# Tail of the peaked path: final head-mean and residual add moved from GpSimd to the Vector engine, with two `s1` buffers and a peeled first Vector trip

A Trainium2 kernel in raw Bass, reviewed for correctness before it was run.

## The reference

~~~python
import numpy as np
import jax
import jax.numpy as jnp
def _softmax(x, axis=-1):
    return jax.nn.softmax(x, axis=axis)
def _gelu(x):
    return jax.nn.gelu(x, approximate=True)
def _silu(x):
    return jax.nn.silu(x)
def _sigmoid(x):
    return jax.nn.sigmoid(x)
def _layernorm(x, axis=-1, eps=1e-5):
    m = jnp.mean(x, axis=axis, keepdims=True)
    v = jnp.var(x, axis=axis, keepdims=True)
    return (x - m) / jnp.sqrt(v + eps)
def _scatter_add(tgt, idx, src, axis=0):
    return tgt.at[idx].add(src)
def _segment_sum(src, seg, n):
    return jax.ops.segment_sum(src, seg, n)
kernel_name = 'mk_adj_preln_d1_adj_128_a03a24'
def setup_inputs(seed: int = 0):
    np.random.seed(seed)
    _w = jnp.asarray
    def _rec_inputs():
        import jax
        import jax.numpy as jnp
        _gk = jax.random.key(seed)
        x = -0.000929 + 1 * jax.random.normal(jax.random.fold_in(_gk, 1), (8192, 128), jnp.float32)
        _a = jax.random.bernoulli(jax.random.fold_in(_gk, 2), 0.000976562, (8192, 8192))
        _a = jnp.logical_or(_a, jnp.eye(8192, dtype=bool))
        _af = _a.astype(jnp.float32)
        _af = _af * jax.random.uniform(jax.random.fold_in(_gk, 3), (8192, 8192), jnp.float32, 0.05, 1e+09)
        adj = _af
        return x, adj
    x, adj = _rec_inputs()
    def _L0_gnn_setup():
        import jax, jax.numpy as jnp
        import numpy as np
        N, F_IN, F_OUT, H = (8192, 128, 128, 4)
        NEG = -1000000000.0
        key = jax.random.key(seed)
        k1, k2, k3, k4, k5 = jax.random.split(key, 5)
        x = jax.random.normal(k1, (N, F_IN), dtype=jnp.float32)
        edge = jax.random.uniform(k2, (N, N)) < 0.05
        mask = jnp.where(edge, 0.0, NEG).astype(jnp.float32)
        def xavier(k, shape, fan_in, fan_out):
            lim = float(np.sqrt(6.0 / (fan_in + fan_out)))
            return jax.random.uniform(k, shape, minval=-lim, maxval=lim, dtype=jnp.float32)
        W = xavier(k3, (H, F_IN, F_OUT), F_IN, F_OUT)
        a_src = xavier(k4, (H, F_OUT), F_OUT, 1)
        a_tgt = xavier(k5, (H, F_OUT), F_OUT, 1)
        return {'x': x, 'mask': mask, 'W': W, 'a_src': a_src, 'a_tgt': a_tgt}
    _L0_gnn_all = _L0_gnn_setup()
    _L0_gnn_in = {k: v for k, v in _L0_gnn_all.items() if k in ('W', 'a_src', 'a_tgt', )}
    del _L0_gnn_all
    return {
        "x": x,
        "adj": adj,
        "L0_gnn_W": _L0_gnn_in["W"],
        "L0_gnn_a_src": _L0_gnn_in["a_src"],
        "L0_gnn_a_tgt": _L0_gnn_in["a_tgt"],
    }
def reference(x, adj, L0_gnn_W, L0_gnn_a_src, L0_gnn_a_tgt):
    import jax
    import jax.numpy as jnp
    def _L0_gnn_ref(x, mask, W, a_src, a_tgt):
        import jax, jax.numpy as jnp
        import numpy as np
        N, F_IN, F_OUT, H = (8192, 128, 128, 4)
        NEG = -1000000000.0
        proj = jnp.einsum('nf,hfo->hno', x, W)
        s_src = jnp.einsum('hno,ho->hn', proj, a_src)
        s_tgt = jnp.einsum('hno,ho->hn', proj, a_tgt)
        scores = jax.nn.leaky_relu(s_src[:, :, None] + s_tgt[:, None, :], negative_slope=0.2)
        attn = jax.nn.softmax(mask[None, :, :] + scores, axis=1)
        vals = jnp.einsum('hij,hjo->hio', attn, proj)
        vals = vals + x[None, :, :]
        vals = jax.nn.elu(vals)
        return vals.mean(axis=0)
    h = jnp.maximum(_layernorm(x, axis=-1), 0.0)
    x = x + _L0_gnn_ref(h, adj, L0_gnn_W, L0_gnn_a_src, L0_gnn_a_tgt)
    return x
_drawn_inputs = setup_inputs
def setup_inputs(seed=0):
    import zlib
    import numpy as np
    out = dict(_drawn_inputs(seed))
    spreads = {}
    factors = {}
    for name, (base, spread) in spreads.items():
        noise = np.random.default_rng([zlib.crc32(name.encode()), seed]).standard_normal(out[name].shape)
        drawn = base * np.exp(spread * noise) if base else spread * noise
        out[name] = jnp.asarray(drawn.astype(out[name].dtype))
    for name, factor in factors.items():
        out[name] = (out[name] * factor).astype(out[name].dtype)
    return out
~~~

## The kernel before

This version passed the check below.

~~~python
from contextlib import ExitStack
import concourse.bass as bass
from concourse import mybir
P = 128
F32 = mybir.dt.float32
F16 = mybir.dt.float16
FP8 = mybir.dt.float8e5
I32 = mybir.dt.int32
ALU = mybir.AluOpType
ACT = mybir.ActivationFunctionType
AX = mybir.AxisListType
EPS = 1e-5
SLOPE = 0.2
KAPPA = 2.0 ** -5
GAP = 16.5 / KAPPA
UNDERFLOW = 105.0
ROUNDING = 2.0 ** -22
HSCALE = 2.0 ** 12
class Arena:
    def __init__(self, tensor, start=0):
        self.tensor, self.at = tensor, start
    def take(self, dims, dt=F32, size=4):
        count = 1
        for d in dims:
            count *= d
        words = count * size // 4
        assert self.at + words <= self.tensor.shape[1], (self.at, words)
        v = self.tensor[:, self.at:self.at + words]
        self.at += words
        if size != 4:
            v = v.bitcast(dt)
        names = "abcd"[:len(dims)]
        if len(dims) > 1:
            v = v.rearrange("p (" + " ".join(names) + ") -> p " + " ".join(names),
                            **{n: d for n, d in zip(names, dims)})
        return v
def gat_kernel(nc, x, adj, W, a_src, a_tgt, out):
    N, F = x.shape
    H, _, O = W.shape
    NT = N // P
    CH = 8
    NC = NT // CH
    assert F == P and O == P and H * O == 512 and NT % (2 * CH) == 0
    with ExitStack() as ctx:
        def sb(name, shape, dt=F32):
            return ctx.enter_context(nc.sbuf_tensor(name, shape, dt))
        c = dict(N=N, F=F, H=H, O=O, NT=NT, CH=CH, NC=NC)
        c["w_sb"] = sb("w_sb", [P, H, O])
        c["wst"] = sb("wst", [P, 2 * H])
        c["ident"] = sb("ident", [P, P])
        c["ones"] = sb("ones", [P, P])
        c["mean"] = sb("mean", [P, NT])
        c["rstd"] = sb("rstd", [P, NT])
        c["nmr"] = sb("nmr", [P, NT])
        c["flag"] = sb("flag", [1, 1], I32)
        c["arena"] = sb("arena", [P, 52150])
        c["x_t"] = x.rearrange("(t p) f -> p t f", p=P)
        c["out_t"] = out.rearrange("(t p) f -> p t f", p=P)
        c["adj_t"] = adj.rearrange("(t p) j -> p t j", p=P)
        c["psum"] = [ctx.enter_context(nc.psum_tensor(f"ps{b}", [P, 1024], F32)) for b in range(4)]
        peaked_path(nc, ctx, c, W, a_src, a_tgt)
        dense_path(nc, ctx, c)
def peaked_path(nc, ctx, c, W, a_src, a_tgt):
    F, H, O, NT = (c[k] for k in ("F", "H", "O", "NT"))
    w_sb, wst, ident, ones, mean, rstd, nmr, flag = (
        c[k] for k in ("w_sb", "wst", "ident", "ones", "mean", "rstd", "nmr", "flag"))
    x_t, out_t, adj_t = (c[k] for k in ("x_t", "out_t", "adj_t"))
    NP = 4
    PT = NT // NP
    G = 8
    NG = NT // G
    RT = NT // G
    RC = RT * P
    LAST_MAX = 5
    def sem(name):
        return ctx.enter_context(nc.semaphore(name))
    A = Arena(c["arena"])
    acc = A.take([NT, P])
    h4 = A.take([NT, F])
    units = A.take([G, G, RC], FP8, 1)
    strips = A.take([2, NT, P])
    S0 = A.at - 2 * NT * P
    rowmax = A.take([2, P])
    PARTS = A.at
    parts = A.take([2, G, 2, F], F16, 2)
    cert = A.take([2, G + 1])
    hist = A.take([NT, G + 1])
    cmx = A.take([2])
    small = A.take([4])
    bad = A.take([4])
    tot = A.take([NT])
    wsq = A.take([2 * H])
    flag_f = A.take([1])
    B = Arena(c["arena"])
    a_bc = B.take([2, H, O])
    a_w = B.take([2, H, O])
    L = Arena(c["arena"], PARTS)
    stats = L.take([NT, 6])
    half = L.take([NT])
    var = L.take([NT])
    D = Arena(c["arena"], S0)
    BT = 4
    x_rows = D.take([2, RT, F])
    stage = D.take([2, RC])
    v = D.take([2, BT, H, O])
    e = D.take([2, H, O])
    s2 = D.take([BT, 2, O])
    s1 = D.take([BT, O])
    osb = D.take([2, RT, O])
    turned_ps = [c["psum"][b][:, :].rearrange("p (t i) -> p t i", i=P) for b in range(2)]
    prod_ps = [c["psum"][2 + b] for b in range(2)]
    proj_ps = [c["psum"][b // 2][:, (b % 2) * 512:(b % 2 + 1) * 512] for b in range(4)]
    s_w = sem("weights_landed")
    s_x = [sem(f"x{i}_landed") for i in range(NP)]
    s_ones = sem("ones_set")
    s_ident = sem("ident_set")
    s_set = sem("setup_vector")
    s_sqrt = sem("setup_sqrt")
    s_stat = sem("layernorm_statistics")
    s_pool = sem("layernorm_steps")
    s_acc0 = sem("acc_cleared")
    s_hi = sem("high_parts")
    s_parts = sem("parts_ready")
    f_kept = sem("cert_kept")
    f_in = [sem(f"strip_piece{i}_landed") for i in range(2 * NP)]
    f_turn = sem("range_turned")
    f_exp = sem("range_exped")
    f_max = sem("half_strip_max")
    f_mt = sem("maxima_turned")
    f_mx = sem("column_max")
    f_nb = sem("bias_ready")
    f_prod = sem("range_product")
    f_acc = sem("range_added")
    w_pe = sem("waited_tensor")
    w_act = sem("waited_scalar")
    w_pool = sem("waited_gpsimd")
    t_x = [sem(f"x_rows{b}_landed") for b in range(2)]
    t_p = sem("tail_projected")
    t_v = sem("tail_v")
    t_e = sem("tail_exp")
    t_u = sem("tail_exp_below_one")
    t_m = sem("tail_elu")
    t_s2 = sem("tail_two_heads")
    t_s1 = sem("tail_head_sum")
    t_o = sem("tail_rows")
    t_out = [sem(f"tail_stored{b}") for b in range(2)]
    g_d = sem("check_vector")
    g_n = sem("check_norms")
    g_b = sem("check_turned")
    def unit(parity, k, r):
        return units[:, k, r, :] if parity == 0 else units[:, r, k, :]
    def order(s, r):
        place = LAST_MAX + 1 if r == G else r + (r > LAST_MAX)
        return (1 + (G + 1) * s + place) % 2
    def strips_of(engine, body, before_products=None):
        def group(g, parity, product, strips_here):
            for k in strips_here:
                body(g, parity, k, k % 2, product, k == G - 1 and isinstance(g, int) and g == NG - 1)
        group(0, 0, False, range(G))
        if before_products:
            before_products()
        with engine.Fori(0, (NG - 2) // 2) as gg:
            group(gg * 2 + 1, 1, True, range(G))
            group(gg * 2 + 2, 0, True, range(G))
        group(NG - 1, 1, True, range(G))
    def tail_of(engine, body):
        with engine.Fori(0, G // 2 - 1) as kk:
            body(kk, True)
        body(G // 2 - 1, False)
    CHECKS = 18
    with nc.Block() as block:
        @block.sync
        def _(sp):
            sp.sem_inc(f_turn, 2 * G)
            def strip(s, q):
                for i in range(NP):
                    sp.wait_ge(f_turn, s * G + (i + 1) * (G // NP))
                    sp.dma_start(strips[:, q, i * PT:(i + 1) * PT, :],
                                 adj_t[:, i * PT:(i + 1) * PT, bass.ds(s * P, P)]).then_inc(f_in[q * NP + i], 16)
            strip(0, 0)
            sp.dma_start(w_sb[:, :, :], W.rearrange("h f o -> f h o")).then_inc(s_w, 16)
            sp.dma_start(a_bc[:, 0], a_src.partition_broadcast(P)).then_inc(s_w, 16)
            sp.dma_start(a_bc[:, 1], a_tgt.partition_broadcast(P)).then_inc(s_w, 16)
            for i in range(NP):
                sp.dma_start(h4[:, i * PT:(i + 1) * PT, :], x_t[:, i * PT:(i + 1) * PT, :]).then_inc(s_x[i], 16)
            strip(1, 1)
            with sp.Fori(1, NT // 2) as ss:
                for q in range(2):
                    strip(ss * 2 + q, q)
            sp.wait_ge(f_turn, (NT + 2) * G)
            for q in range(2):
                sp.dma_start(x_rows[:, q], x_t[:, q * RT:(q + 1) * RT, :]).then_inc(t_x[q], 16)
            def tail(kk, more):
                for q in range(2):
                    sp.wait_ge(t_o, (kk * 2 + q + 1) * (RT // BT))
                    if more:
                        sp.dma_start(x_rows[:, q], x_t[:, bass.ds((kk * 2 + q + 2) * RT, RT), :]).then_inc(t_x[q], 16)
                    sp.dma_start(out_t[:, bass.ds((kk * 2 + q) * RT, RT), :], osb[:, q]).then_inc(t_out[q], 16)
            tail_of(sp, tail)
            for q in range(2):
                sp.wait_ge(t_out[q], 16 * (G // 2 + 1))
        @block.gpsimd
        def _(pool):
            pool.sem_inc(t_out[0], 16)
            pool.sem_inc(t_out[1], 16)
            pool.memset(ones[:, :], 1.0).then_inc(s_ones, 1)
            pool.wait_ge(s_ones, 1)
            pool.affine_select(ident[:, :], ones[:, :], pattern=[[-1, P]], compare_op=ALU.is_equal,
                               fill=0.0, base=0, channel_multiplier=1).then_inc(s_ident, 1)
            pool.sem_inc(f_kept, 2)
            pool.wait_ge(s_set, 2)
            pool.memset(acc, 0.0).then_inc(s_acc0, 1)
            halves = [slice(0, NT // 2), slice(NT // 2, NT)]
            def spread(a, half_):
                return a[:, half_].unsqueeze(2).to_broadcast([P, NT // 2, F])
            def layernorm_step(i):
                t = halves[i % 2]
                if i == 0:
                    pool.wait_ge(s_stat, 4)
                if i >= 2:
                    pool.wait_ge(s_pool, i - 1)
                if i < 2:
                    ins = pool.tensor_tensor(h4[:, t, :], h4[:, t, :], spread(rstd, t), ALU.mult)
                elif i < 4:
                    ins = pool.tensor_tensor(h4[:, t, :], h4[:, t, :], spread(nmr, t), ALU.add)
                else:
                    ins = pool.tensor_scalar(h4[:, t, :], h4[:, t, :], 0.0, HSCALE, ALU.max, ALU.mult)
                ins.then_inc(s_pool, 1)
            def split(g, parity):
                rows = h4[:, bass.ds(g * G, G), :]
                pool.tensor_copy(parts[:, parity, :, 0, :], rows).then_inc(s_hi, 1)
                pool.wait_ge(s_hi, g + 1)
                pool.sem_inc(w_pool, 1)
                pool.tensor_tensor(parts[:, parity, :, 1, :], rows, parts[:, parity, :, 0, :],
                                   ALU.subtract).then_inc(s_parts, 1)
            def strip(g, parity, k, q, product, is_last):
                pool.wait_ge(f_exp, (g * G + k + 1) * G + 2)
                pool.tensor_copy(hist[:, g * G + k, :], cert[:, q, :]).then_inc(f_kept, 1)
                if not product and k < 6:
                    layernorm_step(k)
                if k == 6:
                    if not product:
                        pool.wait_ge(s_pool, 6)
                    split(g, parity)
            strips_of(pool, strip)
            def tail(kk, more):
                for b in range(2 * RT // BT):
                    n = kk * (2 * RT // BT) + b
                    q, at = b * BT // RT, b * BT % RT
                    pool.wait_ge(t_m, (n + 1) * BT + 2)
                    pool.tensor_tensor(s2, v[:, b % 2, :, 0:2, :], v[:, b % 2, :, 2:4, :], ALU.add).then_inc(t_s2, 1)
                    pool.wait_ge(t_s2, n + 3)
                    pool.tensor_tensor(s1, s2[:, :, 0, :], s2[:, :, 1, :], ALU.add).then_inc(t_s1, 1)
                    pool.wait_ge(t_s1, 2 * n + 1)
                    pool.sem_inc(w_pool, 1)
                    pool.tensor_scalar(s1, s1, 1.0 / H, None, ALU.mult).then_inc(t_s1, 1)
                    if at == 0:
                        pool.wait_ge(t_x[q], (kk + 1) * 16)
                        pool.wait_ge(t_out[q], (kk + 1) * 16)
                    pool.wait_ge(t_s1, 2 * n + 2)
                    pool.tensor_tensor(osb[:, q, at:at + BT, :], s1, x_rows[:, q, at:at + BT, :],
                                       ALU.add).then_inc(t_o, 1)
            tail_of(pool, tail)
        @block.tensor
        def _(pe):
            def turn_maxima(s, b):
                pe.wait_ge(f_max, s * 2 + 2)
                for hf in range(2):
                    mm = pe.transpose(turned_ps[b][:, hf, :], rowmax[:, hf, :], ident[:, :])
                mm.then_inc(f_mt, 1)
            def product_part(block01, r, parity, out_ps):
                for part in range(2):
                    for n in range(RC // 512):
                        mm = pe.matmul(out_ps[:, n * 512:(n + 1) * 512], parts[:, parity, r, part, :],
                                       block01[:, n * 512:(n + 1) * 512],
                                       start=(r == 0 and part == 0), stop=(r == G - 1 and part == 1))
                return mm
            def strip(g, parity, k, q, product, is_last):
                s = g * G + k
                pe.wait_ge(f_exp, s * G + 1)
                if product and k == 0:
                    pe.wait_ge(s_parts, g)
                if product:
                    pe.wait_ge(f_acc, s - G + 1)
                    pe.sem_inc(w_pe, 1)
                done = 0
                for r in range(G):
                    while product and done < min(G, r + 2):
                        mm = product_part(unit(parity, k, done), done, 1 - parity, prod_ps[q])
                        done += 1
                        if done == G:
                            mm.then_inc(f_prod, 1)
                    if r == 1:
                        pe.wait_ge(f_mx, s + 1)
                        pe.wait_ge(f_exp, s * G + 2)
                    elif r == G - 1 and not is_last:
                        pe.wait_ge(f_mx, s + 2)
                    elif r > LAST_MAX:
                        pe.wait_ge(f_exp, s * G + r + 2 - (r == G - 1))
                    elif r > 1:
                        pe.wait_ge(f_exp, s * G + r + 1)
                    if r % (G // NP) == 0:
                        pe.wait_ge(f_in[q * NP + r // (G // NP)], (s - q) * 8 + 16)
                    for m in range(RT):
                        mm = pe.transpose(turned_ps[order(q, r)][:, m, :], strips[:, q, r * RT + m, :], ident[:, :])
                    mm.then_inc(f_turn, 1)
                    if r == LAST_MAX and not is_last:
                        pe.wait_ge(f_exp, s * G + LAST_MAX + 2)
                        turn_maxima(s + 1, order(q, G))
            def last_product(k, q):
                pe.wait_ge(f_acc, k + NT - G + 1)
                for r in range(G):
                    mm = product_part(unit(0, k, r), r, 1, prod_ps[q])
                mm.then_inc(f_prod, 1)
            def tail(k):
                pe.wait_ge(f_acc, k + NT - G + 3)
                for m in range(RT):
                    pe.wait_ge(t_v, k * RT + m + 1)
                    pe.matmul(proj_ps[m % 4], stage[:, k % 2, m * P:(m + 1) * P],
                              w_sb[:, :, :].rearrange("f h o -> f (h o)"), start=True, stop=True).then_inc(t_p, 1)
                    if k + 2 < G:
                        mm = product_part(unit(0, k + 2, m), m, 1, prod_ps[k % 2])
                        if m == G - 1:
                            mm.then_inc(f_prod, 1)
            pe.wait_ge(s_ident, 1)
            turn_maxima(0, 0)
            strips_of(pe, strip)
            pe.wait_ge(s_parts, NG)
            pe.wait_ge(f_exp, NT * G + 2)
            last_product(0, 0)
            pe.wait_ge(g_d, 1)
            pe.matmul(proj_ps[3][:, 0:2 * H], ones[:, :], wsq[:, :], start=True, stop=True).then_inc(g_n, 1)
            last_product(1, 1)
            pe.wait_ge(g_d, CHECKS - 2)
            pe.transpose(proj_ps[2][0:1, 0:P], bad[:, 0:1], ident[:, :]).then_inc(g_b, 1)
            pe.wait_ge(g_d, CHECKS)
            for k in range(G):
                tail(k)
        @block.scalar
        def _(act):
            def strip(g, parity, k, q, product, is_last):
                s = g * G + k
                act.wait_ge(f_nb, s + 1)
                act.wait_ge(f_kept, s + 1)
                for r in range(G):
                    act.wait_ge(f_turn, s * G + r + 1 + 2 * G)
                    act.sem_inc(w_act, 1)
                    act.activation(unit(parity, k, r), turned_ps[order(q, r)][:, :, :].rearrange("p t i -> p (t i)"),
                                   ACT.Exp, scale=KAPPA, bias=cert[:, q, G:G + 1],
                                   accum_out=cert[:, q, r:r + 1], saturate=False).then_inc(f_exp, 1)
                if not product and k == 0:
                    act.wait_ge(s_set, 4)
                    act.activation(half[:, :], var[:, :], ACT.Sqrt).then_inc(s_sqrt, 1)
            def tail(kk, more):
                for m in range(2 * RT):
                    n = kk * 2 * RT + m
                    act.wait_ge(t_v, n + 5)
                    act.wait_ge(t_m, n + 1)
                    act.activation(e[:, m % 2], v[:, m // BT % 2, m % BT], ACT.Exp).then_inc(t_e, 1)
                    act.wait_ge(t_e, n + 1)
                    act.activation(e[:, m % 2], e[:, m % 2], ACT.Relu, scale=-1.0, bias=1.0).then_inc(t_u, 1)
            act.sem_inc(f_exp, 2)
            strips_of(act, strip)
            tail_of(act, tail)
        @block.vector
        def _(dve):
            def strip_max(s, q, landed):
                for hf in range(2):
                    for i in range(NP // 2):
                        dve.wait_ge(f_in[q * NP + hf * NP // 2 + i], landed)
                    dve.tensor_reduce(rowmax[:, hf, :],
                                      strips[:, q, hf * NT // 2:(hf + 1) * NT // 2, :].rearrange("p t c -> p c t"),
                                      AX.X, ALU.max).then_inc(f_max, 1)
            def column_max(s, b, q):
                dve.wait_ge(f_mt, s + 1)
                dve.tensor_reduce(cmx[:, 0:1], turned_ps[b][:, 0:2, :], AX.XY, ALU.max).then_inc(f_mx, 1)
                dve.wait_ge(f_mx, s + 1)
                dve.wait_ge(f_kept, s + 1)
                dve.tensor_scalar(cert[:, q, G:G + 1], cmx[:, 0:1], -KAPPA, None, ALU.mult).then_inc(f_nb, 1)
            def strip(g, parity, k, q, product, is_last):
                s = g * G + k
                if not is_last:
                    strip_max(s + 1, 1 - q, (s + q) * 8 + 16)
                    column_max(s + 1, order(q, G), 1 - q)
                if not product and k == 0:
                    dve.wait_ge(s_sqrt, 1)
                    dve.reciprocal(rstd[:, :], half).then_inc(s_stat, 1)
                    dve.wait_ge(s_stat, 3)
                    dve.scalar_tensor_tensor(nmr[:, :], mean[:, :], -1.0, rstd[:, :], ALU.mult, ALU.mult).then_inc(s_stat, 1)
                if product:
                    dve.wait_ge(f_prod, s - G + 1)
                    rows = acc[:, k * RT:(k + 1) * RT, :].rearrange("p t i -> p (t i)")
                    dve.scalar_tensor_tensor(rows, prod_ps[q][:, :], 1.0 / HSCALE, rows,
                                             ALU.mult, ALU.add).then_inc(f_acc, 1)
            def last_add(k, q):
                dve.wait_ge(f_prod, k + NT - G + 1)
                dve.scalar_tensor_tensor(stage[:, q, :], prod_ps[q][:, :], 1.0 / HSCALE,
                                         acc[:, bass.ds(k * RT, RT), :].rearrange("p t i -> p (t i)"),
                                         ALU.mult, ALU.add).then_inc(f_acc, 1)
            def tail(kk, more):
                def elu(n, m):
                    dve.wait_ge(t_u, n + 1)
                    tile = v[:, m // BT % 2, m % BT]
                    dve.scalar_tensor_tensor(tile, e[:, m % 2], -1.0, tile, ALU.mult, ALU.max).then_inc(t_m, 1)
                for q in range(2):
                    for mq in range(RT):
                        m = q * RT + mq
                        n = kk * 2 * RT + m
                        dve.wait_ge(t_p, n + 1)
                        if m % BT == 0:
                            dve.wait_ge(t_s2, kk * (2 * RT // BT) + m // BT + 1)
                        dve.scalar_tensor_tensor(v[:, m // BT % 2, m % BT],
                                                 h4[:, n, :].unsqueeze(1).to_broadcast([P, H, O]), 1.0 / HSCALE,
                                                 proj_ps[m % 4].rearrange("p (h o) -> p h o", h=H),
                                                 ALU.mult, ALU.add).then_inc(t_v, 1)
                        if m > 1:
                            elu(n - 2, m - 2)
                    if more:
                        last_add(kk * 2 + q + 2, q)
                for m in range(2 * RT - 2, 2 * RT):
                    elu(kk * 2 * RT + m, m)
            dve.sem_inc(f_acc, 2)
            dve.sem_inc(t_v, 4)
            dve.sem_inc(t_m, 2)
            dve.sem_inc(t_s2, 2)
            strip_max(0, 0, 16)
            column_max(0, 0, 0)
            dve.wait_ge(s_w, 48)
            for k in range(2):
                ins = dve.tensor_tensor(a_w[:, k], w_sb[:, :, :], a_bc[:, k], ALU.mult)
            ins.then_inc(s_set, 1)
            dve.wait_ge(s_set, 1)
            dve.tensor_reduce(wst[:, :].rearrange("p (k h) -> p k h", k=2), a_w, AX.X, ALU.add).then_inc(s_set, 1)
            dve.wait_ge(s_set, 2)
            dve.tensor_tensor(wsq, wst[:, :], wst[:, :], ALU.mult).then_inc(g_d, 1)
            for i in range(NP):
                dve.wait_ge(s_x[i], 16)
                for t in range(i * PT, (i + 1) * PT):
                    ins = dve.bn_stats(stats[:, t, :], h4[:, t, :])
            ins.then_inc(s_set, 1)
            dve.wait_ge(s_set, 3)
            me, qe, mo, qo = (stats[:, :, i] for i in (1, 2, 4, 5))
            dve.tensor_tensor(mean[:, :], me, mo, ALU.add)
            dve.tensor_tensor(half, me, mo, ALU.subtract)
            dve.tensor_tensor(var, qe, qo, ALU.add).then_inc(s_stat, 1)
            dve.wait_ge(s_stat, 1)
            dve.tensor_scalar(mean[:, :], mean[:, :], 0.5, None, ALU.mult)
            dve.tensor_scalar(var, var, 1.0 / F, EPS, ALU.mult, ALU.add)
            dve.scalar_tensor_tensor(half, half, 0.25, half, ALU.mult, ALU.mult).then_inc(s_stat, 1)
            dve.wait_ge(s_stat, 2)
            dve.tensor_tensor(var, var, half, ALU.add).then_inc(s_set, 1)
            strips_of(dve, strip, lambda: dve.wait_ge(s_acc0, 1))
            last_add(0, 0)
            dve.wait_ge(f_kept, NT + 2)
            lim, neg, nrm = small[:, 0:1], small[:, 1:2], small[:, 2:3]
            count = [1]
            def done(ins):
                ins.then_inc(g_d, 1)
                count[0] += 1
                dve.wait_ge(g_d, count[0])
            done(dve.tensor_reduce(tot, hist[:, :, 0:G], AX.X, ALU.add))
            done(dve.tensor_scalar(tot, tot, 1.0, None, ALU.not_equal))
            done(dve.tensor_reduce(bad[:, 1:2], tot, AX.X, ALU.max))
            done(dve.tensor_reduce(lim, hist[:, :, G], AX.X, ALU.max))
            done(dve.tensor_reduce(neg, hist[:, :, G], AX.X, ALU.min))
            done(dve.tensor_scalar(neg, neg, -1.0, None, ALU.mult))
            done(dve.tensor_tensor(lim, lim, neg, ALU.max))
            done(dve.tensor_scalar(lim, lim, -ROUNDING / KAPPA, GAP - UNDERFLOW, ALU.mult, ALU.add))
            done(dve.tensor_scalar(lim, lim, 0.0, None, ALU.max))
            done(dve.tensor_tensor(lim, lim, lim, ALU.mult))
            dve.wait_ge(g_n, 1)
            done(dve.tensor_reduce(nrm, proj_ps[3][:, 0:2 * H], AX.X, ALU.max))
            done(dve.tensor_scalar(nrm, nrm, 4.0 * F * 1.02, None, ALU.mult))
            done(dve.tensor_tensor(nrm, nrm, lim, ALU.is_lt))
            done(dve.tensor_scalar(bad[:, 2:3], nrm, -1.0, 1.0, ALU.mult, ALU.add))
            done(dve.tensor_tensor(bad[:, 0:1], bad[:, 1:2], bad[:, 2:3], ALU.max))
            dve.wait_ge(g_b, 1)
            done(dve.tensor_reduce(flag_f[0:1, 0:1], proj_ps[2][0:1, 0:P], AX.X, ALU.max))
            done(dve.tensor_copy(flag[:, :], flag_f[0:1, 0:1]))
            assert count[0] == CHECKS
            last_add(1, 1)
            tail_of(dve, tail)
def dense_path(nc, ctx, c):
    N, H, O, NT, CH, NC = (c[k] for k in ("N", "H", "O", "NT", "CH", "NC"))
    w_sb, wst, ident, rstd, nmr, flag, x_t, out_t, adj_t = (
        c[k] for k in ("w_sb", "wst", "ident", "rstd", "nmr", "flag", "x_t", "out_t", "adj_t"))
    def sem(name):
        return ctx.enter_context(nc.semaphore(name))
    A = Arena(c["arena"])
    h = A.take([NT, P])
    big = A.take([H * NT * P])
    src_all = big.rearrange("p (h t i) -> p h t i", h=H, t=NT)
    proj = big.rearrange("p (t h o) -> p t h o", t=NT, h=H)
    nat = [A.take([CH * P]) for b in range(2)]
    z = A.take([H, CH, P])
    hc = A.take([P])
    hT = A.take([P])
    w_bc = A.take([H, P])
    src_row = A.take([H, P])
    st = A.take([NT, 2 * H])
    smax = A.take([H])
    nsmax = A.take([NC, H])
    csum = A.take([NC, H])
    nmax = A.take([NT, H])
    rsum = A.take([NT, H])
    xrow = A.take([O])
    fin = A.take([O])
    v = A.take([H, O])
    e = A.take([H, O])
    pT = [c["psum"][b][:, :].rearrange("p (c i) -> p c i", i=P) for b in range(2)]
    pW = c["psum"][2][:, 0:512].rearrange("p (h i) -> p h i", h=H)
    pH = c["psum"][2][:, 512:512 + P]
    pO = c["psum"][3][:, 0:512].rearrange("p (h i) -> p h i", h=H)
    d_h0 = sem("d_x_landed")
    d_h = sem("d_h_ready")
    d_wbc = sem("d_wbc")
    d_hc = sem("d_hc_copied")
    d_hps = sem("d_h_turned")
    d_hT = sem("d_hT_copied")
    d_small = sem("d_small_products")
    d_small_out = sem("d_small_products_read")
    d_nat = [sem(f"d_nat{b}_landed") for b in range(2)]
    d_turn = sem("d_adj_turned")
    d_zfree = sem("d_z_free")
    d_u = sem("d_u")
    d_l = sem("d_lrelu")
    d_z = sem("d_z_masked")
    d_s = sem("d_z_shifted")
    d_u2 = sem("d_step_max")
    d_e = sem("d_exp")
    d_comb = sem("d_combine")
    d_combe = sem("d_combine_exp")
    d_v = sem("d_final_sum")
    d_ve = sem("d_final_exp")
    d_f = sem("d_final_steps")
    d_fin = sem("d_final_ready")
    d_x = sem("d_xrow_landed")
    d_out = sem("d_out_stored")
    S1 = NT * NC
    COMB = 4
    FINAL = 4
    def dense(eng, program):
        go = eng.value_load(flag[0:1, 0:1], min_val=0, max_val=1)
        with eng.If(go > 0):
            program(eng)
    def dense_sync(sp):
        sp.dma_start(h, x_t).then_inc(d_h0, 16)
        sp.sem_inc(d_out, 16)
        with sp.Fori(0, NT) as j:
            with sp.Fori(0, NC // 2) as c:
                for b in range(2):
                    n = j * NC + c * 2 + b
                    sp.wait_ge(d_turn, n + 1)
                    sp.dma_start(nat[b].rearrange("p (c j) -> p c j", c=CH),
                                 adj_t[:, bass.ds((c * 2 + b) * CH, CH), bass.ds(j * P, P)]).then_inc(d_nat[b], 16)
        with sp.Fori(0, NT) as t:
            sp.wait_ge(d_fin, t + 1)
            sp.dma_start(xrow, x_t[:, t, :]).then_inc(d_x, 16)
            with sp.Fori(0, NC // 2) as g:
                for b in range(2):
                    n = t * NC + g * 2 + b + S1
                    sp.wait_ge(d_turn, n + 1)
                    sp.dma_start(nat[b], adj_t[:, t, bass.ds((g * 2 + b) * CH * P, CH * P)]).then_inc(d_nat[b], 16)
            sp.wait_ge(d_fin, t + 2)
            sp.dma_start(out_t[:, t, :], fin).then_inc(d_out, 16)
        sp.wait_ge(d_out, (NT + 1) * 16)
    def dense_tensor(pe):
        def turn_h(k):
            pe.wait_ge(d_hc, k + 1)
            pe.transpose(pH, hc, ident[:, :]).then_inc(d_hps, 1)
            pe.wait_ge(d_hT, k + 1)
        def spread_src():
            for hd in range(H):
                mm = pe.matmul(pW[:, hd, :], w_bc[:, hd, :], hT, start=True, stop=True, skip_group_check=True)
            return mm
        def turn_adj(n, b, cycle):
            pe.wait_ge(d_nat[b], (cycle + 1) * 16)
            pe.wait_ge(d_z, n + 1)
            for c in range(CH):
                mm = pe.transpose(pT[b][:, c, :], nat[b][:, c * P:(c + 1) * P], ident[:, :])
            mm.then_inc(d_turn, 1)
        pe.sem_inc(d_turn, 2)
        pe.wait_ge(d_wbc, 1)
        with pe.Fori(0, NT) as t:
            turn_h(t)
            spread_src()
            pe.matmul(pH[:, 0:2 * H], hT, wst[:, :], start=True, stop=True).then_inc(d_small, 1)
        with pe.Fori(0, NT) as j:
            with pe.Fori(0, NC // 2) as c:
                for b in range(2):
                    turn_adj(j * NC + c * 2 + b, b, j * (NC // 2) + c)
        with pe.Fori(0, NT) as t:
            turn_h(t + NT)
            pe.matmul(pW[:, :, :], hT, w_sb[:, :, :].rearrange("f h o -> f (h o)"),
                      start=True, stop=True).then_inc(d_small, 1)
        with pe.Fori(0, NT) as t:
            turn_h(t + 2 * NT)
            spread_src().then_inc(d_small, 1)
            pe.wait_ge(d_v, t + 1)
            for gg in range(NC // 2):
                for b in range(2):
                    g = gg * 2 + b
                    n = t * NC + g + S1
                    turn_adj(n, b, (t + NT) * (NC // 2) + gg)
                    pe.wait_ge(d_e, t * NC + g + 1)
                    for c in range(CH):
                        for hd in range(H):
                            mm = pe.matmul(pO[:, hd, :], z[:, hd, c, :], proj[:, g * CH + c, hd, :],
                                           start=(g == 0 and c == 0 and hd == 0), stop=(g == NC - 1 and c == CH - 1),
                                           skip_group_check=True)
                    mm.then_inc(d_zfree, 1)
    def dense_scalar(act):
        def copy_h(k, t):
            act.copy(hc, h[:, t, :]).then_inc(d_hc, 1)
            act.wait_ge(d_hps, k + 1)
            act.copy(hT, pH).then_inc(d_hT, 1)
            act.wait_ge(d_small, k + 1)
        act.wait_ge(d_h, NT + 1)
        with act.Fori(0, NT) as t:
            copy_h(t, t)
            act.copy(src_all[:, :, t, :], pW[:, :, :])
            act.copy(st[:, t, :], pH[:, 0:2 * H]).then_inc(d_small_out, 1)
        with act.Fori(0, NT) as j:
            with act.Fori(0, NC) as c:
                n = j * NC + c
                act.wait_ge(d_s, n + 1)
                for hd in range(H):
                    ins = act.activation(z[:, hd], z[:, hd], ACT.Exp, bias=nsmax[:, c, hd:hd + 1],
                                         accum_out=csum[:, c, hd:hd + 1])
                ins.then_inc(d_zfree, 1)
            act.wait_ge(d_comb, j * COMB + 2)
            act.activation(nsmax, nsmax, ACT.Exp).then_inc(d_combe, 1)
        with act.Fori(0, NT) as t:
            copy_h(t + NT, t)
            act.wait_ge(d_comb, NT * COMB + t + 2)
        with act.Fori(0, NT) as t:
            copy_h(t + 2 * NT, t)
            act.copy(src_row[:, :, :], pW[:, :, :]).then_inc(d_small_out, 1)
            with act.Fori(0, NC) as g:
                n = t * NC + g + S1
                act.wait_ge(d_s, n + 1)
                act.activation(z[:, :, :, :], z[:, :, :, :], ACT.Exp).then_inc(d_e, 1)
            act.wait_ge(d_v, t + 2)
            act.activation(e[:, :, :], v[:, :, :], ACT.Exp).then_inc(d_ve, 1)
    def dense_vector(dve):
        def scores(n, src, tgt, T):
            dve.wait_ge(d_zfree, n + 1)
            dve.tensor_tensor(z[:, :, :, :], src, tgt, ALU.add).then_inc(d_u, 1)
            dve.wait_ge(d_u, n + 1)
            dve.scalar_tensor_tensor(z[:, :, :, :], z[:, :, :, :], SLOPE, z[:, :, :, :],
                                     ALU.mult, ALU.max).then_inc(d_l, 1)
            dve.wait_ge(d_l, n + 1)
            dve.wait_ge(d_turn, n + 3)
            dve.tensor_tensor(z[:, :, :, :], z[:, :, :, :],
                              T[:, :, :].rearrange("p (g c) i -> p g c i", g=1).to_broadcast([P, H, CH, P]),
                              ALU.add).then_inc(d_z, 1)
            dve.wait_ge(d_z, n + 3)
        dve.wait_ge(d_h0, 16)
        with dve.Fori(0, NT) as t:
            dve.tensor_scalar(h[:, t, :], h[:, t, :], rstd[:, bass.ds(t, 1)], nmr[:, bass.ds(t, 1)],
                              ALU.mult, ALU.add).then_inc(d_h, 1)
        dve.wait_ge(d_h, NT)
        dve.tensor_scalar(h, h, 0.0, None, ALU.max).then_inc(d_h, 1)
        dve.sem_inc(d_z, 2)
        dve.sem_inc(d_zfree, 1)
        dve.sem_inc(d_v, 1)
        dve.sem_inc(d_fin, 1)
        for hd in range(H):
            ins = dve.tensor_copy(w_bc[:, hd, :], wst[:, hd:hd + 1].to_broadcast([P, P]))
        ins.then_inc(d_wbc, 1)
        dve.wait_ge(d_small_out, NT)
        with dve.Fori(0, NT) as j:
            with dve.Fori(0, NC // 2) as cc:
                for b in range(2):
                    c = cc * 2 + b
                    n = j * NC + c
                    scores(n, src_all[:, :, bass.ds(c * CH, CH), :],
                           st[:, j, H:2 * H].unsqueeze(2).unsqueeze(3).to_broadcast([P, H, CH, P]), pT[b])
                    dve.tensor_reduce(smax, z[:, :, :, :].rearrange("p h c i -> p h (c i)"), AX.X,
                                      ALU.max).then_inc(d_u2, 1)
                    dve.wait_ge(d_u2, n + 1)
                    dve.tensor_scalar(nsmax[:, c, :], smax, -1.0, None, ALU.mult).then_inc(d_s, 1)
            dve.wait_ge(d_zfree, j * NC + NC + 1)
            dve.tensor_reduce(nmax[:, j, :], nsmax.rearrange("p c h -> p h c"), AX.X,
                              ALU.min).then_inc(d_comb, 1)
            dve.wait_ge(d_comb, j * COMB + 1)
            dve.scalar_tensor_tensor(nsmax, nsmax, -1.0,
                                     nmax[:, j, :].unsqueeze(1).to_broadcast([P, NC, H]),
                                     ALU.mult, ALU.add).then_inc(d_comb, 1)
            dve.wait_ge(d_combe, j + 1)
            dve.tensor_tensor(csum[:, :, :], csum[:, :, :], nsmax, ALU.mult).then_inc(d_comb, 1)
            dve.wait_ge(d_comb, j * COMB + 3)
            dve.tensor_reduce(rsum[:, j, :], csum[:, :, :].rearrange("p c h -> p h c"), AX.X,
                              ALU.add).then_inc(d_comb, 1)
        dve.wait_ge(d_comb, NT * COMB)
        dve.reciprocal(rsum, rsum).then_inc(d_comb, 1)
        dve.wait_ge(d_comb, NT * COMB + 1)
        with dve.Fori(0, NT) as t:
            dve.wait_ge(d_small, t + NT + 1)
            dve.tensor_tensor(proj[:, t], pW[:, :, :], rsum[:, t, :].unsqueeze(2).to_broadcast([P, H, O]),
                              ALU.mult).then_inc(d_comb, 1)
        with dve.Fori(0, NT) as t:
            dve.wait_ge(d_small_out, t + NT + 1)
            for gg in range(NC // 2):
                for b in range(2):
                    n = t * NC + gg * 2 + b + S1
                    tiles = slice((gg * 2 + b) * CH, (gg * 2 + b + 1) * CH)
                    scores(n, src_row[:, :, :].unsqueeze(2).to_broadcast([P, H, CH, P]),
                           st[:, tiles, H:2 * H].rearrange("p c h -> p h c").unsqueeze(3).to_broadcast([P, H, CH, P]),
                           pT[b])
                    dve.tensor_tensor(z[:, :, :, :], z[:, :, :, :],
                                      nmax[:, tiles, :].rearrange("p c h -> p h c").unsqueeze(3).to_broadcast([P, H, CH, P]),
                                      ALU.add).then_inc(d_s, 1)
            dve.wait_ge(d_zfree, (t + 1) * NC + S1 + 1)
            dve.tensor_tensor(v[:, :, :], pO[:, :, :], h[:, t, :].unsqueeze(1).to_broadcast([P, H, O]),
                              ALU.add).then_inc(d_v, 1)
            dve.wait_ge(d_ve, t + 1)
            dve.tensor_scalar(e[:, :, :], e[:, :, :], 1.0, -1.0, ALU.min, ALU.add).then_inc(d_f, 1)
            dve.wait_ge(d_f, t * FINAL + 1)
            dve.tensor_tensor(v[:, :, :], v[:, :, :], e[:, :, :], ALU.max).then_inc(d_f, 1)
            dve.wait_ge(d_f, t * FINAL + 2)
            dve.tensor_tensor(v[:, 0:2, :], v[:, 0:2, :], v[:, 2:4, :], ALU.add).then_inc(d_f, 1)
            dve.wait_ge(d_f, t * FINAL + 3)
            dve.tensor_tensor(v[:, 0, :], v[:, 0, :], v[:, 1, :], ALU.add).then_inc(d_f, 1)
            dve.wait_ge(d_f, t * FINAL + 4)
            dve.wait_ge(d_x, (t + 1) * 16)
            dve.wait_ge(d_out, (t + 1) * 16)
            dve.scalar_tensor_tensor(fin, v[:, 0, :], 1.0 / H, xrow, ALU.mult, ALU.add).then_inc(d_fin, 1)
    with nc.Block() as block:
        @block.sync
        def _(sp):
            dense(sp, dense_sync)
        @block.tensor
        def _(pe):
            dense(pe, dense_tensor)
        @block.scalar
        def _(act):
            dense(act, dense_scalar)
        @block.vector
        def _(dve):
            dense(dve, dense_vector)
_INS = ["x", "adj", "L0_gnn_W", "L0_gnn_a_src", "L0_gnn_a_tgt"]
def kernel(**inputs):
    import numpy as np
    import concourse.bacc as bacc
    from concourse.bass_utils import run_bass_kernel_spmd
    nc = bacc.Bacc("TRN2", target_bir_lowering=False, num_devices=1)
    arrays, args = {}, []
    for name in _INS:
        a = np.ascontiguousarray(inputs[name])
        arrays[f"in_{name}"] = a
        args.append(nc.dram_tensor(f"in_{name}", a.shape, mybir.dt.from_np(a.dtype), kind="ExternalInput").ap())
    shape = inputs["x"].shape
    args.append(nc.dram_tensor("out", shape, F32, kind="ExternalOutput").ap())
    gat_kernel(nc, *args)
    r = run_bass_kernel_spmd(nc, [arrays], core_ids=[0])
    return r.results[0]["out"]
~~~

## The change

The tail's last steps, scaling the head sum by 1/H and adding the residual rows, move off GpSimd and become one fused `scalar_tensor_tensor` on the Vector engine. GpSimd keeps only the two head-sum adds per block of four row tiles. Vector finishes each block two blocks late, so it should rarely wait for GpSimd. `s1` is double-buffered for that lag, the first trip is peeled to skip blocks that do not exist yet, and the last trip drains the final two blocks.

~~~diff
--- before.py
+++ after.py
@@ -104,9 +104,9 @@
     stage = D.take([2, RC])
     v = D.take([2, BT, H, O])
     e = D.take([2, H, O])
     s2 = D.take([BT, 2, O])
-    s1 = D.take([BT, O])
+    s1 = D.take([2, BT, O])
     osb = D.take([2, RT, O])
     turned_ps = [c["psum"][b][:, :].rearrange("p (t i) -> p t i", i=P) for b in range(2)]
     prod_ps = [c["psum"][2 + b] for b in range(2)]
     proj_ps = [c["psum"][b // 2][:, (b % 2) * 512:(b % 2 + 1) * 512] for b in range(4)]
@@ -166,8 +166,9 @@
     def tail_of(engine, body):
         with engine.Fori(0, G // 2 - 1) as kk:
             body(kk, True)
         body(G // 2 - 1, False)
+    NB = 2 * RT // BT
     CHECKS = 18
     with nc.Block() as block:
         @block.sync
         def _(sp):
@@ -243,24 +244,14 @@
                         pool.wait_ge(s_pool, 6)
                     split(g, parity)
             strips_of(pool, strip)
             def tail(kk, more):
-                for b in range(2 * RT // BT):
-                    n = kk * (2 * RT // BT) + b
-                    q, at = b * BT // RT, b * BT % RT
+                for b in range(NB):
+                    n = kk * (NB) + b
                     pool.wait_ge(t_m, (n + 1) * BT + 2)
                     pool.tensor_tensor(s2, v[:, b % 2, :, 0:2, :], v[:, b % 2, :, 2:4, :], ALU.add).then_inc(t_s2, 1)
                     pool.wait_ge(t_s2, n + 3)
-                    pool.tensor_tensor(s1, s2[:, :, 0, :], s2[:, :, 1, :], ALU.add).then_inc(t_s1, 1)
-                    pool.wait_ge(t_s1, 2 * n + 1)
-                    pool.sem_inc(w_pool, 1)
-                    pool.tensor_scalar(s1, s1, 1.0 / H, None, ALU.mult).then_inc(t_s1, 1)
-                    if at == 0:
-                        pool.wait_ge(t_x[q], (kk + 1) * 16)
-                        pool.wait_ge(t_out[q], (kk + 1) * 16)
-                    pool.wait_ge(t_s1, 2 * n + 2)
-                    pool.tensor_tensor(osb[:, q, at:at + BT, :], s1, x_rows[:, q, at:at + BT, :],
-                                       ALU.add).then_inc(t_o, 1)
+                    pool.tensor_tensor(s1[:, b % 2], s2[:, :, 0, :], s2[:, :, 1, :], ALU.add).then_inc(t_s1, 1)
             tail_of(pool, tail)
         @block.tensor
         def _(pe):
             def turn_maxima(s, b):
@@ -396,20 +387,31 @@
                 dve.wait_ge(f_prod, k + NT - G + 1)
                 dve.scalar_tensor_tensor(stage[:, q, :], prod_ps[q][:, :], 1.0 / HSCALE,
                                          acc[:, bass.ds(k * RT, RT), :].rearrange("p t i -> p (t i)"),
                                          ALU.mult, ALU.add).then_inc(f_acc, 1)
-            def tail(kk, more):
+            def tail(kk, more, first=False):
                 def elu(n, m):
                     dve.wait_ge(t_u, n + 1)
                     tile = v[:, m // BT % 2, m % BT]
                     dve.scalar_tensor_tensor(tile, e[:, m % 2], -1.0, tile, ALU.mult, ALU.max).then_inc(t_m, 1)
+                def finish(m):
+                    back = 1 if m < 0 else 0
+                    b = m // BT + back * NB
+                    q, at = b * BT // RT, b * BT % RT
+                    dve.wait_ge(t_s1, (kk - back) * NB + b + 1)
+                    dve.wait_ge(t_x[q], (kk - back + 1) * 16)
+                    dve.wait_ge(t_out[q], (kk - back + 1) * 16)
+                    dve.scalar_tensor_tensor(osb[:, q, at:at + BT, :], s1[:, b % 2], 1.0 / H,
+                                             x_rows[:, q, at:at + BT, :], ALU.mult, ALU.add).then_inc(t_o, 1)
                 for q in range(2):
                     for mq in range(RT):
                         m = q * RT + mq
                         n = kk * 2 * RT + m
+                        if m % BT == 0 and not (first and m < 2 * BT):
+                            finish(m - 2 * BT)
                         dve.wait_ge(t_p, n + 1)
                         if m % BT == 0:
-                            dve.wait_ge(t_s2, kk * (2 * RT // BT) + m // BT + 1)
+                            dve.wait_ge(t_s2, kk * (NB) + m // BT + 1)
                         dve.scalar_tensor_tensor(v[:, m // BT % 2, m % BT],
                                                  h4[:, n, :].unsqueeze(1).to_broadcast([P, H, O]), 1.0 / HSCALE,
                                                  proj_ps[m % 4].rearrange("p (h o) -> p h o", h=H),
                                                  ALU.mult, ALU.add).then_inc(t_v, 1)
@@ -418,8 +420,11 @@
                     if more:
                         last_add(kk * 2 + q + 2, q)
                 for m in range(2 * RT - 2, 2 * RT):
                     elu(kk * 2 * RT + m, m)
+                if not more:
+                    finish(2 * RT - 2 * BT)
+                    finish(2 * RT - BT)
             dve.sem_inc(f_acc, 2)
             dve.sem_inc(t_v, 4)
             dve.sem_inc(t_m, 2)
             dve.sem_inc(t_s2, 2)
@@ -478,9 +483,12 @@
             done(dve.tensor_reduce(flag_f[0:1, 0:1], proj_ps[2][0:1, 0:P], AX.X, ALU.max))
             done(dve.tensor_copy(flag[:, :], flag_f[0:1, 0:1]))
             assert count[0] == CHECKS
             last_add(1, 1)
-            tail_of(dve, tail)
+            tail(0, True, first=True)
+            with dve.Fori(1, G // 2 - 1) as kk:
+                tail(kk, True)
+            tail(G // 2 - 1, False)
 def dense_path(nc, ctx, c):
     N, H, O, NT, CH, NC = (c[k] for k in ("N", "H", "O", "NT", "CH", "NC"))
     w_sb, wst, ident, rstd, nmr, flag, x_t, out_t, adj_t = (
         c[k] for k in ("w_sb", "wst", "ident", "rstd", "nmr", "flag", "x_t", "out_t", "adj_t"))
~~~

## The check

The check is the build for the chip, then a run in the instruction-level simulator with its race detector on. The run must end, and the outputs must be finite and agree with the reference within bounds. The ways it can end:

A. it passes
B. a data race: two accesses to the same memory (SBUF, PSUM or DRAM) that nothing orders, a PSUM bank conflict among them
C. a semaphore race: a wait that different increments can meet, or an increment or clear that is not ordered with a wait and can change what the wait sees
D. deadlock or hang: instructions wait on each other for ever, whether the build finds the cycle, the simulator stops, or the run times out
E. NaN or inf turns up in an output or on the way
F. wrong values: finite, but they differ from the reference by more than the check allows
G. a read of memory that was never written or still holds another tile's data, or an access out of bounds
H. the build refuses the kernel: no space, an operand or instruction that the hardware rules do not allow, or a check of the builder such as low-precision accumulation
I. the chip stops the program with an error

## The review, before the run

Constants: G=8, RT=8, BT=4, NB=4. There are four tail trips and 16 blocks; block n is `kk*4+b`.

**Finish schedule.** Trip 0 skips m=0 and m=4, then finishes blocks 0 and 1 at m=8 and m=12. In a later trip, m=0 gives `finish(-8)`: back=1, b=-2+4=2, q=1, at=0. m=4 gives b=3, at=4. The last trip adds `finish(8)` and `finish(12)`. That makes 16 finishes, each once and in order. The last `t_o` wait in sync is (3*2+1+1)*2 = 16, which matches. `Fori(1, 3)` gives kk=1,2, so `(kk - back)` never goes negative.

**Deadlock.** `finish` of block 4kk at m=8 needs `t_s1 >= 4kk+1`, which needs `t_m >= (4kk+1)*4+2`. By then `elu` has been issued through m=5, so block 0's four are done. At m=12 it has been issued through m=9. At the next trip's m=0 all 16 are out. The `t_x` and `t_out` waits depend only on finishes already issued. No cycle.

**`s1`.** GpSimd writes `s1[:, b % 2]` and Vector reads it after `t_s1 >= n+1`. Reuse by block n is covered by `pool.wait_ge(t_m, (n + 1) * BT + 2)`. Block n's `elu` instructions follow `finish(n-2)` in Vector's program order, so their increments imply the read is over. NB is even, so parity holds across trips.

**`osb`, `x_rows`.** Vector writes `osb` after `t_out[q] >= (kk-back+1)*16`. Only one store per q is in flight, because the next needs finishes that wait on the previous. The initial 16 still comes from GpSimd, and no DMA can add to it before Vector's first finish. `x_rows` is reloaded after both blocks of that q raised `t_o`. `t_o` now has one incrementing engine.

**`v`, `e`, PSUM.** The waits on `t_s2`, `t_v`, `t_p` and `t_u` are unchanged. `finish` sits before a `t_p` wait and touches no PSUM.

**`s2`, least trusted.** The old code waited on `t_s1` after the `s1` add, so that read of `s2` was complete before the next block overwrote it. That wait is gone, and `s2` is still single.
- For blocks 4kk, 4kk+1 and 4kk+2 the order survives indirectly. Their last `elu` runs after v at m=5, 9 and 13, hence after the finish that waited for the previous block's `s1`.
- For block 4kk+3 the last two `elu` run at the end of the trip, before `finish` of 4kk+2. Only GpSimd program order separates the read of `s2` from its overwrite.
- This is write-after-read on one in-order engine over identical partitions. The GPSIMD Engine Reference says each core works on its own 16 partitions and starts the next instruction after finishing its share, so no core can overwrite what it has yet to read.
- The documented same-engine hazard is read-after-write, and `pool.wait_ge(t_s2, n + 3)` still covers that. A detector that demands a semaphore here too would report a race.

**Space and overlay.** The D arena is 2048+2048+4096+1024+1024+1024+2048 = 13312 words, inside the 16384 words of `strips`. The shifted `osb` still lies over strip 1. Its first write follows `t_x`, whose DMA followed `f_turn >= (NT+2)*G`, so all transposes are done.

**Shapes and numerics.** All three operands of the fused step are [128, 4, 128] fp32 in SBUF starting at partition 0. `s1/4 + x` is the same arithmetic as before, and 1/4 is exact. No uninitialised read: trip 0 finishes only written blocks.

**Builder.** Symbolic forms such as `(kk - back) * NB + b + 1` match the existing `(s - q) * 8 + 16`. Three waits before one instruction occurred before.

Chances: A 0.65, B 0.23, C 0.03, D 0.03, E 0.01, F 0.02, G 0.01, H 0.02, I 0.00.

Forecast: A

## The result

The version failed with a data race.

~~~text
RaceCondition: Single-core race (core 0)
WRITE(arena) without proper synchronization with prior op READ(arena) which is Pool instruction #100, but this WRITE is only synchronized with Pool instructions through #99.
Prior Instruction I-614 :  PL TensorTensor wait:S[tail_two_heads]>=R[Pool_tmp_611] out=[dt.float32@arena_set+43008:[[52150, 128], [1, 512]]] in=[dt.float32@arena_set+41984:[[52150, 128], [256, 4], [1, 128]], dt.float32@arena_set+42112:[[52150, 128], [256, 4], [1, 128]]] op=AluOpType.add  update:S[tail_head_sum]++1
Current Instruction I-620 :  PL TensorTensor wait:S[tail_elu]>=R[Pool_tmp_617] out=[dt.float32@arena_set+41984:[[52150, 128], [1, 1024]]] in=[dt.float32@arena_set+38912:[[52150, 128], [512, 4], [1, 256]], dt.float32@arena_set+39168:[[52150, 128], [512, 4], [1, 256]]] op=AluOpType.add  update:S[tail_two_heads]++1
~~~

## The repair

A later version passed the same check. Against the failing version:

~~~diff
--- before.py
+++ after.py
@@ -104,7 +104,7 @@
     stage = D.take([2, RC])
     v = D.take([2, BT, H, O])
     e = D.take([2, H, O])
-    s2 = D.take([BT, 2, O])
+    s2 = D.take([2, BT, 2, O])
     s1 = D.take([2, BT, O])
     osb = D.take([2, RT, O])
     turned_ps = [c["psum"][b][:, :].rearrange("p (t i) -> p t i", i=P) for b in range(2)]
@@ -202,6 +202,7 @@
                 sp.wait_ge(t_out[q], 16 * (G // 2 + 1))
         @block.gpsimd
         def _(pool):
+            pool.sem_inc(t_s1, 2)
             pool.sem_inc(t_out[0], 16)
             pool.sem_inc(t_out[1], 16)
             pool.memset(ones[:, :], 1.0).then_inc(s_ones, 1)
@@ -248,9 +249,10 @@
                 for b in range(NB):
                     n = kk * (NB) + b
                     pool.wait_ge(t_m, (n + 1) * BT + 2)
-                    pool.tensor_tensor(s2, v[:, b % 2, :, 0:2, :], v[:, b % 2, :, 2:4, :], ALU.add).then_inc(t_s2, 1)
+                    pool.wait_ge(t_s1, n + 1)
+                    pool.tensor_tensor(s2[:, b % 2], v[:, b % 2, :, 0:2, :], v[:, b % 2, :, 2:4, :], ALU.add).then_inc(t_s2, 1)
                     pool.wait_ge(t_s2, n + 3)
-                    pool.tensor_tensor(s1[:, b % 2], s2[:, :, 0, :], s2[:, :, 1, :], ALU.add).then_inc(t_s1, 1)
+                    pool.tensor_tensor(s1[:, b % 2], s2[:, b % 2, :, 0, :], s2[:, b % 2, :, 1, :], ALU.add).then_inc(t_s1, 1)
             tail_of(pool, tail)
         @block.tensor
         def _(pe):
@@ -397,7 +399,7 @@
                     back = 1 if m < 0 else 0
                     b = m // BT + back * NB
                     q, at = b * BT // RT, b * BT % RT
-                    dve.wait_ge(t_s1, (kk - back) * NB + b + 1)
+                    dve.wait_ge(t_s1, (kk - back) * NB + b + 3)
                     dve.wait_ge(t_x[q], (kk - back + 1) * 16)
                     dve.wait_ge(t_out[q], (kk - back + 1) * 16)
                     dve.scalar_tensor_tensor(osb[:, q, at:at + BT, :], s1[:, b % 2], 1.0 / H,
~~~

## Which parts matter

Each of these was run through the same check:

- only the part of the repair at lines 107 to 107 (from `s2 = D.take([BT, 2, O])`) of the failing version: was refused by the build ("AssertionError: tensor_tensor free size mismatch: AP[0] has 2048 elements per partition, AP[1] has 1024 elements per partition /   line 203, in peaked_path: @block.gpsimd /   line 254, in _: tail_of(pool, tail)")
- only the part of the repair at lines 205 to 205 (from `pool.sem_inc(t_out[0], 16)`) of the failing version: failed with a data race ("RaceCondition: Single-core race (core 0) / READ(arena) without proper synchronization with prior op WRITE(arena) which is Pool instruction #96, but this READ is only synchronized with Pool instructions through #94. / Prior Instruction I-593 :  PL TensorTensor wait:S[tail_two_heads]>=R[Pool_tmp_590] out=[dt.float32@arena_set+43008:[[52150, 128], [1, 512]]] in=[dt.float32@arena_set+41984:[[52150, 128], [256, 4], [1, 128]], dt.float32@arena_set+42112:[[52150, 128], [256, 4], [1, 128]]] op=AluOpType.add  update:S[tail_head_sum]++1")
- only the part of the repair at lines 251 to 253 (from `pool.tensor_tensor(s2, v[:, b % 2, :, 0:2, :], v[:, b % 2, :, 2:4, :],`) of the failing version: was refused by the build ("AssertionError: tensor_tensor free size mismatch: AP[0] has 256 elements per partition, AP[1] has 1024 elements per partition /   line 203, in peaked_path: @block.gpsimd /   line 255, in _: tail_of(pool, tail)")
- only the part of the repair at lines 400 to 400 (from `dve.wait_ge(t_s1, (kk - back) * NB + b + 1)`) of the failing version: deadlocked ("DeadlockException: Deadlock detected! / simulate(): machine quiescent with 41 timeline(s) still parked — deadlock: /   core 0 I-4653: parked on DeviceAcquire { device: Engine { engine: PE, component: WAIT_STAGE }, role: OTHER, parts: DeviceParts { mask: 65535, mode: 0 } }")
- the repair without its part at lines 107 to 107 (from `s2 = D.take([BT, 2, O])`) of the failing version: was refused by the build ("AssertionError: tensor_tensor free size mismatch: AP[0] has 256 elements per partition, AP[1] has 1024 elements per partition /   line 203, in peaked_path: @block.gpsimd /   line 256, in _: tail_of(pool, tail)")
- the repair without its part at lines 205 to 205 (from `pool.sem_inc(t_out[0], 16)`) of the failing version: deadlocked ("DeadlockException: Deadlock detected! / simulate(): machine quiescent with 41 timeline(s) still parked — deadlock: /   core 0 I-4661: parked on DeviceAcquire { device: Engine { engine: PE, component: WAIT_STAGE }, role: OTHER, parts: DeviceParts { mask: 65535, mode: 0 } }")

## Why

**The fault.** In the failing version `s2` is one buffer, `s2 = D.take([BT, 2, O])`. For each block GpSimd writes it with `pool.tensor_tensor(s2, v[:, b % 2, :, 0:2, :], ...)` and reads it with `pool.tensor_tensor(s1[:, b % 2], s2[:, :, 0, :], s2[:, :, 1, :], ALU.add)`. The change removed `pool.wait_ge(t_s1, 2 * n + 1)`, which followed that read and proved it complete before the next block's write.

**Which blocks.** `s2` starts at word 41984, `s1` at 43008 and `v` at 36864. I-614 writes 43008, which is `s1[:, 0]`, so b is even. I-620 reads from 38912, which is `v[:, 1]`, so b is odd. The pair is b=0 then 1, or b=2 then 3.

For b=1, `pool.wait_ge(t_m, (n + 1) * BT + 2)` needs the block's last `elu`, which Vector issues at m=9. That follows `finish(0)` at m=8, which waited on `t_s1` for block 0. The pair is ordered.

For b=3 the last `elu` comes after m=15. The latest finish by then is block 1's, at m=12; block 2's comes at m=0 of the next trip, or after the `elu` loop in the last trip. Nothing waits for block 2's `s1` add, so the pair is b=2 then 3.

**The message.** Block 2's `s2` write is #99, covered by `pool.wait_ge(t_s2, n + 3)`. Its `s1` add is #100, and nothing covers it. Hence "only synchronized with Pool instructions through #99".

The trip follows from the run of line 205 alone. There #96 is the `s1` add that Vector read too early. A preload of 2 makes `finish(0)` pass at once, with knowledge reaching only #94, so #96 is block 0's `s1` add. At two Pool operations per block, #100 is block 2's in trip 0. This assumes that the added `sem_inc` is not numbered. Parity supports it: both #96 and #100 are `s1` adds.

**The repair.** Lines 107 and 251–253 alternate two `s2` buffers and add `pool.wait_ge(t_s1, n + 1)`. With `t_s1` preloaded to 2, that wait means blocks 0 to n-2 have been read, and n-2 is the last user of the buffer. This is real ordering, not a silenced check.

Lines 205 and 400 only keep the `t_s1` count consistent.
- **Line 205 alone** lets Vector read `s1` early: a race.
- **Line 400 alone** makes `finish(0)`, at m=8, wait for three `s1` adds. Block 1's add needs the `elu` that Vector issues later, at m=9, so Vector holds up what it waits for: deadlock.
- **The repair without line 205** leaves Pool waiting for `t_s1 >= 1` before block 0, and only Pool's later `s1` adds raise it: deadlock.
- **Lines 107 or 251–253 alone, and the repair without 107,** were refused for mismatched shapes.

**Not settled.** No run splits the new wait from the indexing in 251–253. The indexing alone may suffice: block 3's buffer was last read by #98, within the reported #99 (not run). Keeping one `s2` and adding `pool.wait_ge(t_s1, n)` before its write, with no preload, should also order the pair (not run).

## On a chip

Probably only the checker objects. The Trainium skill's "GPSIMD Engine Reference" says each core serves the same 16 partitions of every instruction and starts the next after finishing its share, and the stale read it reports is between different cores; here read and overwrite fall on the same partitions. No chip run is shown, so this is an inference.

## The review in hindsight

The review found the exact spot and still forecast A. It wrote that for block 4kk+3 "Only GpSimd program order separates the read of `s2` from its overwrite", and even that "A detector that demands a semaphore here too would report a race".

The step that went wrong is the closing of that suspicion: "This is write-after-read on one in-order engine over identical partitions." That answers whether a chip would be harmed. The check is a simulator with a race detector, and the forecast leaned, unchecked, on program order on one engine counting as order there.

The code gave a hint before any run. The passing kernel had `pool.wait_ge(t_s1, 2 * n + 1)` between this read and the next write of `s2`. The review itself noted "That wait is gone, and `s2` is still single", with no replacement for one block in four. That deserved more than 0.23 for B.

Its chains for the other three blocks, and its counts for `t_o`, `t_s1` and the finishes, hold up against the code.

## What to carry to other kernels

When a change removes a wait, list every buffer that wait protected, including a buffer the same engine reads and then overwrites. Here the detector reported a write after a read on one engine, GpSimd, because no semaphore showed that the read had completed. If the remaining order runs through another engine at a lag, trace it for every block of the trip: here it held for three blocks in four. Settle separately what the chip tolerates and what the check demands.
